# A change to a kernel

A Trainium2 kernel in raw Bass. Each change is traced through the code before it is run; then its result is given, and at the end why.

## The inputs

From the reference program:

~~~python
kernel_name = 'mk_decoder_postln_d1_seqx_r4_98a34b'
~~~

The reference program's inputs, by name, type and shape:

~~~text
x: float32 [4, 512, 256]
ctx_1024: float32 [4, 512, 256]
L0_attn_w_in: float32 [128, 256]
L0_attn_w_out: float32 [256, 128]
L0_attn_w_gate: float32 [256, 256]
L0_attn_b_gate: float32 [256]
L0_attn_log_decay: float32 [64]
L0_attn_frequency: float32 [64]
L0_attn_coupling: float32 [4, 16, 16]
L0_attn_w_mlp1: float32 [1024, 256]
L0_attn_b_mlp1: float32 [1024]
L0_attn_w_mlp2: float32 [256, 1024]
L0_attn_b_mlp2: float32 [256]
L0_attn_ln1_g: float32 [256]
L0_attn_ln1_b: float32 [256]
L0_attn_ln2_g: float32 [256]
L0_attn_ln2_b: float32 [256]
L0_xattn_wq_w: float32 [256, 256]
L0_xattn_wq_b: float32 [256]
L0_xattn_wk_w: float32 [256, 256]
L0_xattn_wk_b: float32 [256]
L0_xattn_wv_w: float32 [256, 256]
L0_xattn_wv_b: float32 [256]
L0_xattn_wo_w: float32 [256, 256]
L0_xattn_wo_b: float32 [256]
L0_ffn_Wr: float32 [48, 256]
L0_ffn_W1: float32 [48, 4, 256, 256]
L0_ffn_b1: float32 [48, 4, 256]
L0_ffn_W2: float32 [48, 4, 256, 64]
L0_ffn_b2: float32 [48, 4, 64]
~~~

## The kernel

This version passes the check below. Parts that the changes do not touch are left out, as marked.

~~~python
from contextlib import ExitStack
import numpy as np
import concourse.bass as bass
from concourse import mybir
F32 = mybir.dt.float32
BF16 = mybir.dt.bfloat16
U32 = mybir.dt.uint32
I32 = mybir.dt.int32
ALU = mybir.AluOpType
ACT = mybir.ActivationFunctionType
AX = mybir.AxisListType
P = 128
B, T, D = 4, 512, 256
TT = T // P
KT = D // P
NK = 64
C = 64
NCH = T // C
# ... lines 19 to 21 left out
NH, HD = 16, 16
GH = 4
# ... lines 24 to 32 left out
E, S = 48, 4
# ... lines 34 to 37 left out
RING = 6
# ... lines 39 to 54 left out
def _cut(tiles, cuts):
    banks = [(i, n, heads) for i in tiles
             for n, heads in enumerate(SHARED_Q[i], sum(len(q) for q in SHARED_Q[:i]))]
    return banks[:cuts[0]], banks[cuts[0]:cuts[1]], banks[cuts[1]:]
SCORED = [_cut(tiles, cuts) for tiles, cuts in zip(TILES_OF, CUTS)]
TASKS = {
# ... lines 61 to 68 left out
    (2, 3): ([], [("turn", 0, -1), ("turn", 1, -1)], [], []),
# ... lines 70 to 72 left out
IN_TIME = sorted((g + NG * -ahead, j, n, m, name, k, ahead) for (g, j), lists in TASKS.items()
                 for n, names in enumerate(lists) for m, (name, k, ahead) in enumerate(names))
HIDDEN = (4, 5, 0, 1)
TWO_PI_HI = 6.28125
TWO_PI_LO = 2 * np.pi - 6.28125
ROUND = 12582912.0
# ... lines 79 to 82 left out
class Signal:
    def __init__(self, sem, per, unit=1):
        self.s, self.per, self.unit = sem, per, unit
    def now(self, b, k):
        return (b * self.per + (self.per + k)) * self.unit
    def before(self, b, k):
        return (b * self.per + k) * self.unit
def build(nc, x, ctx_in, w_in, w_gate, w_out, coupling, w_mlp1, w_mlp2, w_q, w_kv, w_o, w_r,
# ... lines 91 to 94 left out
    pieces = nc.dram_tensor("pieces", (2, NPC, KT, P, T), BF16, kind="Internal").ap()
    stack = ExitStack()
    with stack:
        def sb(name, shape, dt=F32):
            return stack.enter_context(nc.sbuf_tensor(name, shape, dt))
        def sem(name):
            return stack.enter_context(nc.semaphore(name))
        def signal(name, per, unit=1):
            return Signal(sem(name), per, unit)
        PS = stack.enter_context(nc.psum_tensor("PS", [P, 8 * 512], F32))
        def bank(n, k=1):
            return PS[:, n * 512:(n + k) * 512]
        X = sb("X", [P, B * TT, D])
        Y = sb("Y", [P, B * TT, D])
        A = sb("arena", [P, ARENA])
# ... lines 110 to 112 left out
        cos_t = sb("cos_t", [P, C])
        sin_t = sb("sin_t", [P, C])
        sin_u = sb("sin_u", [P, C])
# ... lines 116 to 134 left out
        def carve(n):
            a = used[0]
            used[0] += n
            assert used[0] <= ARENA, used
            return A[:, a:a + n]
        wm1_s = carve(KT * MLP).rearrange("p (k n) -> p k n", k=KT)
        wm2_s = carve(MT * D).rearrange("p (k n) -> p k n", k=MT)
        xT2 = carve(KT * T).rearrange("p (k n) -> p k n", k=KT)
        xn = carve(TT * D).rearrange("p (t n) -> p t n", t=TT)
        wi_s = carve(KT * P).rearrange("p (k n) -> p k n", k=KT)
        wg_s = carve(KT * D).rearrange("p (k n) -> p k n", k=KT)
        wc_s = carve(D)
        wout_s = carve(D)
        hid = carve(MT * T).rearrange("p (k n) -> p k n", k=MT)
        mlp_end = used[0]
        cb_s = carve(P)
        decay = carve(T)
        rot = carve(T)
        rot2 = carve(T)
        ysc = carve(T)
        yc = carve(T)
        ys = carve(T)
        xT1 = carve(KT * T).rearrange("p (k n) -> p k n", k=KT)
        gz = carve(TT * D).rearrange("p (t n) -> p t n", t=TT)
# ... lines 159 to 167 stand in the diff
        QTs = carve(NH * T // 2).bitcast(BF16).rearrange("p (h n) -> p h n", h=NH)
        pbs = carve(2 * GH * T)
        pb = [pbs[:, n * GH * T:(n + 1) * GH * T].rearrange("p (h n) -> p h n", h=GH)
              for n in range(2)]
        oTs = carve(T)
        assert used[0] >= mlp_end
        aT = carve(KT * T).rearrange("p (k n) -> p k n", k=KT)
        Vb = carve(TT * NH * VW).rearrange("p (t h v) -> p t h v", t=TT, h=NH)
        prepared = used[0]
        kp = carve(NPC * KT * T // 2).bitcast(BF16).rearrange("p (c k n) -> p c k n", c=NPC, k=KT)
        kr = carve(KT * T).rearrange("p (k n) -> p k n", k=KT)
        cTs = [carve(KT * T).rearrange("p (k n) -> p k n", k=KT) for _ in range(2)]
# ... lines 180 to 190 left out
        assert NPC * KT * T // 2 + KT * T <= W1C
        used[0] = 0
        slot = [ring_a[:, n, :] for n in range(3)] + [A[:, prepared:prepared + W1C + W2C]]
        slot += [carve(W1C + W2C) for _ in range(3)]
        assert used[0] <= prepared <= ARENA - W1C - W2C
# ... lines 196 to 254 left out
        setup = sem("setup")
        trig = sem("trig")
        wc_mm = sem("wc_mm")
        x_in = signal("x_in", 1, 16)
        ln1 = signal("ln1", 2 * TT + TT)
        rs1 = signal("rs1", 2)
        xt1 = signal("xt1", 1)
        xe1 = signal("xe1", 2)
        beta = signal("beta", 2)
        rots = signal("rots", 6)
        gpre = signal("gpre", 1)
        gact = signal("gact", 1)
        yrot = signal("yrot", 4)
        hmm = signal("hmm", 1)
        hgs = signal("hgs", 1)
        res = signal("res", 3)
        ln2 = signal("ln2", 3 * TT)
        rs2 = signal("rs2", 2)
# ... lines 273 to 278 left out
        rs3 = signal("rs3", 2)
# ... lines 280 to 355 left out
        fout = sem("fout")
        stored = sem("stored")
        vset = sem("vset")
        pool_held = sem("pool_held")
        dve_held = sem("dve_held")
        offs = sem("offs")
        b2_in = sem("b2_in")
# ... lines 363 to 369 stand in the diff
            return bank(b - 1, 2).rearrange("p (t d) -> p t d", d=D)
        def logit_rows(b):
            return slice(64, P) if isinstance(b, int) and b >= 2 else slice(0, 64)
        def chain(p):
            return (p % 2, p // 2) if p < APART else (0, p - APART // 2)
        x_v = x.rearrange("b (t p) d -> b p t d", p=P)
        ctx_v = ctx_in.rearrange("b (k p) t -> b p k t", p=P)
# ... lines 377 to 381 left out
        def wide(ap, n):
            return ap.unsqueeze(1).to_broadcast([ap.shape[0], n, ap.shape[1]])
        spare_banks = [5, 7]
        score_banks, exp_banks = (0, 1, 2), (3, 4)
        def spare(k):
            return bank(spare_banks[k % 2])
        def slots(b, do, first=False, last=False):
            for g in range(NG):
                prev = (b, g - 1) if g > 0 else None if first else (b - 1, NG - 1)
                then = (b, g + 1) if g + 1 < NG else None if last else (b + 1, 0)
                for j in range(TT):
                    steps = [], [], [], []
                    for n, names in enumerate(TASKS.get((g, j), ())):
                        steps[n].extend((name, b + ahead, k) for name, k, ahead in names
                                        if not (first and ahead < 0 or last and ahead > 0))
# ... lines 397 to 399 left out
        late = [(name, 0, k) for *_, name, k, ahead in IN_TIME if name == "value" and ahead > 0]
        finish = [(name, B - 1, k) for *_, name, k, ahead in IN_TIME if ahead < 0]
        halves = (slice(0, NK), slice(NK, P)), (slice(NK, P), slice(0, NK))
        block = stack.enter_context(nc.Block())
        @block.sync
        def _(sp):
            sp.sem_inc(x_in.s, 16)
# ... lines 407 to 436 left out
            sp.wait_ge(consts, CONSTS)
            for a in range(1, 4):
                sp.dma_start(sums_all[a], wide(zrow[:], B * TT)).then_inc(zsum, 16)
            for g in c_in:
                sp.sem_inc(g.s, 16)
            sp.sem_inc(xs_in.s, 16)
            sp.sem_inc(x2o.s, 32)
            sp.sem_inc(k_out.s, 16)
            sp.sem_inc(q_out.s, 16)
            for g in kq_in:
                sp.sem_inc(g.s, NRD * 16)
# ... lines 448 to 460 left out
            def pieces_in(b, g, n, dst, runs, landed):
                heads = slice(GH * g, GH * g + GH)
                at = GH * (g % 2)
                if g == 0:
                    sp.wait_ge(landed.s, landed.now(b, 1))
                for r, c in enumerate(runs):
                    part = pieces[n, c, g // 2].rearrange("(d h) t -> d h t", d=HD)[:, at:at + GH, :]\
                        .rearrange("d h t -> d (h t)")
                    sp.dma_start(dst[HD * r:HD * r + HD, heads, :].rearrange("p h t -> p (h t)"),
                                 part).then_inc(kq_in[g].s, 16)
# ... lines 471 to 480 left out
            sp.wait_ge(ln2.s, ln2.now(B - 1, 3 * TT))
            sp.wait_ge(res.s, res.now(B - 1, 3))
# ... lines 483 to 522 left out
            for g in w1_ring + w2_ring + b_ring:
                sp.sem_inc(g.s, 16)
# ... lines 525 to 547 left out
            for b in range(B):
                tiles = slice(b * TT, (b + 1) * TT)
# ... lines 550 to 557 left out
                sp.dma_start(X[:, b * TT:(b + 1) * TT, :], sums_v[0, b]).then_inc(fin_in[b], 16)
            for b in range(B - 1):
                sp.wait_ge(fout, (b + 1) * TT)
                sp.dma_start(out_v[:, b * TT:(b + 1) * TT, :], X[:, b * TT:(b + 1) * TT, :])\
                    .then_inc(stored, 16)
            sp.wait_ge(fnorm, 2)
            sp.dma_start(out_v[:, B * TT - 2:B * TT, :], X[:, B * TT - 2:B * TT, :])\
                .then_inc(stored, 16)
# ... lines 566 to 573 stand in the diff
                ins.then_inc(consts, 1)
            def settle():
                pool.wait_ge(consts, step[0])
            const(pool.memset(ident[:], 0.0))
            const(pool.memset(identb[:], 0.0))
            const(pool.memset(causal[:], 0.0))
            const(pool.memset(mhalf[:], -0.5))
            const(pool.memset(zrow[:], 0.0))
            const(pool.memset(decay, 1.0))
            const(pool.iota(ph_i, pattern=[[1, C]], base=0, channel_multiplier=0))
# ... lines 584 to 591 left out
            const(pool.memset(decay.rearrange("p (n c) -> p n c", c=C)[:, :, C - 1:C], 0.0))
            def root(norm, rs, b, k):
                pool.wait_ge(norm.s, norm.now(b, k))
                pool.sem_inc(pool_held, 1)
                pool.tensor_scalar(ve[:], mv[:, :, 1], EPS, None, ALU.add).then_inc(rs.s, 1)
                pool.wait_ge(rs.s, rs.now(b, 1))
                pool.tensor_tensor(rstd[:], ve[:], mhalf[:], ALU.pow).then_inc(rs.s, 1)
            def rotated(b):
                pool.wait_ge(rots.s, rots.now(b, 6))
                pool.wait_ge(hmm.s, hmm.before(b, 1))
                y3 = ysc.rearrange("p (n c) -> p n c", c=C)
                pool.tensor_tensor(yc.rearrange("p (n c) -> p n c", c=C), y3,
                                   wide(cos_t[:], NCH), ALU.mult).then_inc(yrot.s, 1)
            def ahead(b):
                xb, yb = X[:, bass.ts(b, TT), :], Y[:, bass.ts(b, TT), :]
                pool.wait_ge(ln2.s, ln2.now(b, 3 * TT))
                pool.sem_inc(pool_held, 1)
                pool.tensor_tensor(xb, xb, yb, ALU.add).then_inc(res.s, 1)
                pool.wait_ge(res.s, res.now(b, 2))
                pool.wait_ge(rows_in, 16)
                pool.sem_inc(pool_held, 1)
                pool.tensor_tensor(xb, xb, wide(row[:, R_M2:R_M2 + D], TT), ALU.add)\
                    .then_inc(res.s, 1)
            def recurrence(b, then=True):
                rotated(b)
                if then:
                    root(ln1, rs1, b + 1, 2 * TT)
# ... lines 619 to 625 stand in the diff
            recurrence(B - 1, then=False)
            root(ln3, rs3, B - 2, 1 + 2 * TT)
            pool.wait_ge(b2_in, 16)
            for c in range(NPC):
                pool.tensor_copy(b2_p[:, c, :], b2_f).then_inc(b2_split, 1)
                pool.wait_ge(b2_split, 2 * c + 1)
                if c + 1 < NPC:
                    pool.tensor_tensor(b2_f, b2_f, b2_p[:, c, :], ALU.subtract)\
                        .then_inc(b2_split, 1)
                    pool.wait_ge(b2_split, 2 * c + 2)
            pool.wait_ge(hmm.s, hmm.now(B - 1, 1))
# ... lines 637 to 649 left out
            root(ln3, rs3, B - 1, 1 + 2 * TT)
            pool.wait_ge(rs3.s, rs3.now(B - 1, 2))
            for g in (xob, msk, rs4):
                pool.sem_inc(g.s, g.per)
            def with_bias(b):
                xb = X[:, bass.ts(b, TT), :]
                pool.wait_ge(xs_in.s, xs_in.now(b, 1))
                pool.sem_inc(pool_held, 1)
                pool.tensor_tensor(xb, xb, wide(row[:, R_O:R_O + D], TT), ALU.add)\
                    .then_inc(xob.s, 1)
            def pool_slot(b, g, j, prev, then, *steps):
                pool.wait_ge(exq.s, exq.now(b, g * NSH + FIRST[j] + len(SHARED[j])))
                pool.sem_inc(pool_held, 1)
# ... lines 663 to 666 left out
                for name, c, k in steps[0] + steps[1] + steps[2] + steps[3]:
                    if name == "bias":
                        with_bias(c)
                    elif name == "stats":
                        root(ln4, rs4, c, 2 + 2 * TT)
# ... lines 672 to 675 left out
            root(ln4, rs4, B - 1, 2 + 2 * TT)
            pool.sem_inc(six.s, six.per * six.unit)
# ... lines 678 to 680 left out
            pool.memset(off[64:P, :], float(B * T)).then_inc(offs, 1)
# ... lines 682 to 687 left out
            lo = slice(0, 64)
# ... lines 689 to 693 left out
            def gather(p, u, again=False):
                if again:
                    pool.wait_ge(xgt.s, xgt.now(p - RING, 1))
                    pool.sem_inc(pool_held, 1)
# ... lines 698 to 703 left out
            def scatter(p, u):
                pool.wait_ge(six.s, six.now(p, 1))
                pool.sem_inc(pool_held, 1)
                home, ahead = chain(p)
                if ahead > 0:
                    pool.wait_ge(scattered[home], 16 * ahead)
                pool.wait_ge(yws.s, p + 3)
                pool.sem_inc(pool_held, 1)
                pool.indirect_dma_start(
                    sums, bass.IndirectOffsetOnAxis(ap=sidx[u], axis=0), ye[u], None,
                    compute_op=ALU.add).then_inc(scattered[home], 16)
# ... lines 715 to 720 left out
            for n in range(2):
                pool.wait_ge(places_in, n + 1)
                pool.memset(far_off[64 * n:64 * n + 64, :], float(n * B * T + B * TT // 2))                    .then_inc(places_in, 1)
# ... lines 724 to 730 left out
            for b in range(2):
                tiles = slice(b * TT, (b + 1) * TT)
                pool.wait_ge(joined, b + 1)
                pool.wait_ge(home1_in[b], 16)
                pool.tensor_tensor(Y[:, tiles, :], Y[:, tiles, :], apart_sums[0][:, tiles, :],
                                   ALU.add).then_inc(three, 1)
            pool.wait_ge(three, 2)
            for b in range(B - 1):
                tiles = slice(b * TT, (b + 1) * TT)
                pool.wait_ge(fvar, (b + 1) * TT)
                pool.tensor_scalar(fve[:, tiles], fmv[:, tiles, 1], EPS, None, ALU.add)\
# ... lines 742 to 746 left out
                pool.tensor_tensor(fshift[:, tiles], fmv[:, tiles, 0], frstd[:, tiles], ALU.mult)\
                    .then_inc(froot, 1)
                pool.wait_ge(froot, 4 * b + 3)
                pool.tensor_scalar(fshift[:, tiles], fshift[:, tiles], -1.0, None, ALU.mult)\
                    .then_inc(froot, 1)
            last = slice((B - 1) * TT, B * TT)
# ... lines 753 to 756 left out
            pool.tensor_tensor(fshift[:, last], fshift[:, last], frstd[:, last], ALU.mult)\
                .then_inc(froot, 1)
        @block.vector
        def _(dve):
            for g in (ln1, rots, gpre, hgs, ln2, ln3):
                dve.sem_inc(g.s, g.per)
            step = [0]
            def link(ins):
                step[0] += 1
                ins.then_inc(setup, 1)
                dve.wait_ge(setup, step[0])
            def statistics(sig, src, first, b, k):
                tile = lambda t: src[:, first + t, :]
                dve.sem_inc(dve_held, 1)
# ... lines 771 to 773 left out
                dve.sem_inc(dve_held, 1)
                for t in range(TT):
                    dve.bn_aggr(mv[:, t, :], stats[:, t, :]).then_inc(sig.s, 1)
            def norm(sig, rs, src, dst, first, b, before=None):
# ... lines 778 to 781 left out
                for t in range(TT):
                    dve.tensor_scalar(dst(t), tile(t),
                                      mv[:, t, 0:1], rstd[:, t:t + 1],
                                      ALU.subtract, ALU.mult).then_inc(sig.s, 1)
            def ln_in(b):
                ln_in_statistics(b)
                ln_in_norm(b)
            def ln_in_statistics(b):
                dve.wait_ge(x_in.s, x_in.now(b, 1))
                statistics(ln1, X, b * TT, b, 0)
            def ln_in_norm(b):
                norm(ln1, rs1, X, lambda t: xn1[:, t, :], b * TT, b, (xt1.s, xt1.before(b, 1)))
            dve.wait_ge(x_in.s, x_in.now(0, 1))
            statistics(ln1, X, 0, 0, 0)
            dve.wait_ge(consts, CONSTS)
# ... lines 797 to 819 stand in the diff
                dve.wait_ge(beta.s, beta.now(b, 1))
                dve.tensor_tensor(rot.rearrange("p (n c) -> p n c", c=C), ps0,
                                  wide(cos_t[:], NCH), ALU.mult).then_inc(rots.s, 1)
                for to, at in halves:
                    dve.tensor_tensor(rot2.rearrange("p (n c) -> p n c", c=C)[to], ps0[at],
                                      wide(sin_u[at, :], NCH), ALU.mult).then_inc(rots.s, 1)
                dve.wait_ge(rots.s, rots.now(b, 3))
                dve.tensor_tensor(rot, rot, rot2, ALU.add).then_inc(rots.s, 1)
                dve.wait_ge(rots.s, rots.now(b, 4))
                dve.wait_ge(yrot.s, yrot.before(b, 3))
                dve.tensor_tensor_scan(ysc[:, ::-1], decay[:, ::-1], rot[:, ::-1], 0.0,
                                       ALU.mult, ALU.add).then_inc(rots.s, 1)
                dve.wait_ge(rots.s, rots.now(b, 5))
                first = ysc.rearrange("p (n c) -> p n c", c=C)[:, 1:, 0]
                dve.tensor_tensor(first, first, ps0[:, :NCH - 1, C - 1], ALU.add)\
                    .then_inc(rots.s, 1)
# ... lines 836 to 841 stand in the diff
            def turned_back(b):
                dve.wait_ge(yrot.s, yrot.now(b, 3))
                dve.tensor_tensor(yc, yc, ys, ALU.add).then_inc(yrot.s, 1)
            def gate_in(b):
                dve.wait_ge(beta.s, beta.now(b, 2))
                dve.wait_ge(w_gate_s, 32)
                dve.wait_ge(hgs.s, hgs.before(b, 1))
                dve.tensor_tensor(gz, bank(6, 2).rearrange("p (t n) -> p t n", t=TT),
                                  wide(row[:, R_GATE:R_GATE + D], TT), ALU.add)\
                    .then_inc(gpre.s, 1)
            def gate_out(b):
                dve.wait_ge(gact.s, gact.now(b, 1))
                dve.wait_ge(hmm.s, hmm.now(b, 1))
                dve.tensor_tensor(hg, bank(2, 2).rearrange("p (t n) -> p t n", t=TT), gz,
                                  ALU.mult).then_inc(hgs.s, 1)
            def residual(b):
                dve.wait_ge(hgs.s, hgs.now(b, 1))
                dve.tensor_tensor(Y[:, bass.ts(b, TT), :], X[:, bass.ts(b, TT), :], hg,
                                  ALU.add).then_inc(res.s, 1)
            def ln_mid(b):
                dve.wait_ge(res.s, res.now(b, 1))
                statistics(ln2, Y, b * TT, b, 0)
                norm(ln2, rs2, Y, lambda t: xn[:, t, :], b * TT, b, (xt2.s, xt2.before(b, 1)))
            def ln_out(b):
                dve.wait_ge(res.s, res.now(b, 3))
                dve.wait_ge(m2.s, m2.now(b, 1))
                xb = X[:, bass.ts(b, TT), :]
                dve.tensor_tensor(xb, bank(6, 2).rearrange("p (t n) -> p t n", t=TT), xb,
                                  ALU.add).then_inc(ln3.s, 1)
            def ln_out_norm(b):
                dve.wait_ge(ln3.s, ln3.now(b, 1))
                statistics(ln3, X, b * TT, b, 1)
                norm(ln3, rs3, X, lambda t: X[:, b * TT + t, :], b * TT, b)
            def recurrence(b, then=True):
                rotate(b)
                crossed(b)
                turned_back(b)
                gate_in(b)
                if then:
                    ln_in(b + 1)
# ... lines 882 to 891 stand in the diff
            residual(0)
            ln_mid(0)
            with dve.Fori(0, B - 2) as b:
                recurrence(b + 1)
                ln_out(b)
                ln_out_norm(b)
            recurrence(B - 1, then=False)
            ln_out(B - 2)
            ln_out_norm(B - 2)
            for g in (vev, ksd, qsd, mxs, mneg, odv, ln4):
                dve.sem_inc(g.s, g.per)
            dve.wait_ge(rows_in, 16)
            dve.tensor_reduce(own[SK:SX, :], ident[SK:SX, SK:SX]
                              .rearrange("p (h c) -> p h c", h=GH), AX.X, ALU.add)\
                .then_inc(owns, 1)
            dve.wait_ge(res.s, res.now(B - 1, 1))
            def rest(read, done, parts, left, bias):
                def step(b, m):
                    dve.wait_ge(read.s, read.now(b, m + 1))
                    dve.wait_ge(done.s, done.before(b, KT + 1))
                    dve.scalar_tensor_tensor(left[:, m, :], spare(m), vec[:, bias + m:bias + m + 1],
                                             parts[:, 0, m, :], ALU.add, ALU.subtract)\
                        .then_inc(done.s, 1)
                return step
            def last_piece(read, done, parts, left):
                def step(b, k):
                    dve.wait_ge(read.s, read.now(b, KT + 1))
                    dve.wait_ge(done.s, done.now(b, KT))
                    dve.tensor_tensor(parts[:, 2], left, parts[:, 1], ALU.subtract)\
                        .then_inc(done.s, 1)
                return step
            def dve_value(b, m):
# ... lines 924 to 927 left out
                for t in range(TT):
                    ins = dve.tensor_tensor(Vb[:, t, 8 * m:8 * m + 8, 0:HD],
                                            spare(m)[:, t * P:(t + 1) * P]
                                            .rearrange("p (h d) -> p h d", d=HD), bias, ALU.add)
                ins.then_inc(vev.s, 1)
            def maxima(group, banks):
                for i, u, heads in banks:
# ... lines 935 to 940 left out
                    dve.tensor_reduce(Mx[:, g % 2, i, heads[0]:heads[-1] + 1],
                                      bank(score_banks[(g * NSH + u) % 3])[:, 0:len(heads) * w]
                                      .rearrange("p (h n) -> p h n", h=len(heads)),
                                      AX.X, ALU.max).then_inc(mxs.s, 1)
            def negate(b, g):
# ... lines 946 to 948 left out
                dve.tensor_scalar(d[:, :, :, 0], m, -1.0, None, ALU.mult).then_inc(mneg.s, 1)
                dve.wait_ge(mneg.s, mneg.now(b, 4 * g + 1))
                dve.scalar_tensor_tensor(Mr[:], m, -1.0, d[:, :, :, 0], ALU.mult, ALU.subtract)\
                    .then_inc(mneg.s, 1)
                dve.scalar_tensor_tensor(d[:, :, :, 1], m, -1.0, d[:, :, :, 0], ALU.mult,
                                         ALU.subtract).then_inc(mneg.s, 1)
                dve.wait_ge(mneg.s, mneg.now(b, 4 * g + 3))
                dve.tensor_tensor(d[:, :, :, 2], Mr[:], d[:, :, :, 1], ALU.subtract)\
                    .then_inc(mneg.s, 1)
            def divide(b, g):
# ... lines 959 to 964 left out
                dve.tensor_tensor(
                    otok[:, :, g * GH * HD:(g + 1) * GH * HD]
                    .rearrange("p t (h v) -> p t h v", h=GH), o[:, :, :, 0:HD],
                    rden[:].unsqueeze(3).to_broadcast([P, TT, GH, HD]), ALU.mult)\
                    .then_inc(odv.s, 1)
            def dve_output(b, m):
# ... lines 971 to 974 left out
                dve.tensor_tensor(x2b[:, 2 * m:2 * m + 2, :],
                                  spare(m).rearrange("p (t n) -> p t n", t=2),
                                  X[:, bass.ds(b * TT + 2 * m, 2), :], ALU.add).then_inc(ln4.s, 1)
# ... lines 978 to 1020 left out
            for m in range(2):
# ... lines 1022 to 1026 left out
                pair = slice(2 * m, 2 * m + 2)
                dve.tensor_tensor(x2b[:, pair, :], bank(m).rearrange("p (t n) -> p t n", t=2),
                                  X[:, (B - 1) * TT + 2 * m:(B - 1) * TT + 2 * m + 2, :], ALU.add)\
# ... lines 1030 to 1039 left out
            for g in (hed, hbs, yws):
                dve.sem_inc(g.s, g.per)
# ... lines 1042 to 1053 left out
            lo = slice(0, 64)
            tile_of = far_v
            then(dve.tensor_scalar(tile_of, top_i, float(1 / P), 0.5 / P - 0.5, ALU.mult, ALU.add))
            then(dve.tensor_scalar(tile_of, tile_of, ROUND, ROUND, ALU.add, ALU.subtract))
            then(dve.scalar_tensor_tensor(top_f, tile_of, 1.0 / (B * TT) - P, top_i, ALU.mult,
                                          ALU.add))
            then(dve.tensor_scalar(far_i[lo, :], top_f[64:P, ::-1], 0.5, None, ALU.add))
            then(dve.tensor_tensor(sel_i[lo, :], top_f[lo, :], far_i[lo, :], ALU.subtract))
            dve.wait_ge(far_in, 1)
            then(dve.tensor_tensor(pick[lo, :], top_v[lo, :], near_v[lo, :], ALU.is_ge))
            then(dve.tensor_tensor(sel_i[lo, :], sel_i[lo, :], pick[lo, :], ALU.mult))
            then(dve.tensor_tensor(sel_i[lo, :], sel_i[lo, :], far_i[lo, :], ALU.add))
            assert steps[0] == CHOSEN, steps
            then(dve.tensor_tensor(sel_v[lo, :], top_v[lo, :], near_v[lo, :], ALU.max))
            then(dve.tensor_scalar(smx[lo, 1:2], top_v[lo, 0:1], near_v[lo, CAP - 1:CAP], -1.0,
                                   ALU.max, ALU.mult))
            assert steps[0] == SHIFTED, steps
            rows_at = bank(0)[:, 32:32 + NP]
            dve.wait_ge(icm, 1)
            then(dve.tensor_scalar(icol, rows_at, float(B * TT), None, ALU.mult))
            assert steps[0] == ROWS, steps
            dve.wait_ge(offs, 4)
            then(dve.tensor_scalar(jcf, rows_at, float(B * TT), off, ALU.mult, ALU.add))
            apart = jcf.rearrange("p (n a) -> p n a", a=2)[:, 0:APART // 2, 1]
            then(dve.tensor_scalar(apart, apart, float(2 * B * T), None, ALU.add))
# ... lines 1079 to 1081 left out
            then(dve.tensor_scalar(sel_v[lo, :], sel_v[lo, :], smx[lo, 3:4], None, ALU.mult))
            assert steps[0] == WEIGHED, steps
            dve.wait_ge(icm, 2)
            then(dve.tensor_copy(wcol, bank(0)[:, 0:NP]))
            assert steps[0] == TOPK, steps
            dve.wait_ge(b1_in, 16)
            def second_half(p):
                dve.wait_ge(h1m.s, h1m.now(p, 2))
                dve.wait_ge(htm.s, htm.before(p, 2))
                dve.tensor_copy(HB[:, 512:1024], bank(2)).then_inc(hed.s, 1)
            def hidden_bias(p):
                for a in range(2):
# ... lines 1094 to 1096 left out
                    dve.tensor_tensor(
                        hb[:, a * 512:(a + 1) * 512].rearrange("p (c n) -> p c n", c=8),
                        bank(3 + a).rearrange("p (c n) -> p c n", c=8),
                        b1_s[:, bass.ds(p, 1), 4 * a:4 * a + 4, :]
                        .rearrange("p e c a -> p (e c a)").unsqueeze(2).to_broadcast([P, 8, CAP]),
                        ALU.add).then_inc(hbs.s, 1)
            def weigh(p, u, free):
# ... lines 1104 to 1106 left out
                dve.tensor_scalar(ye[u % RING], bank(5 + u % 2)[:, 0:D], wcol[:, bass.ds(p, 1)],
                                  None, ALU.mult).then_inc(yws.s, 1)
            def choose(p):
# ... lines 1110 to 1112 left out
                for h, first in enumerate((off, far_off)):
                    half = slice(h * B * TT // 2, (h + 1) * B * TT // 2)
                    dve.tensor_scalar(chosen[p - NP + KEPT][:, half, :], places, first,
                                      jcf[:, p:p + 1], ALU.add, ALU.is_equal).then_inc(hot, 1)
            def join(b):
                dve.wait_ge(apart_in[b], 32)
                part = [m[:, b * TT:(b + 1) * TT, :] for m in apart_sums]
                dve.tensor_tensor(part[0], part[0], part[1], ALU.add).then_inc(joined, 1)
# ... lines 1121 to 1132 left out
            for u in range(RING):
                p = NP - RING + u
                home, ahead = chain(p - RING)
                if p + 1 < NP:
                    second_half(p + 1)
                weigh(p, u, (scattered[home], 16 * (ahead + 1)))
# ... lines 1139 to 1144 left out
            def four(b):
                tiles = slice(b * TT, (b + 1) * TT)
# ... lines 1147 to 1151 left out
                dve.tensor_tensor(X[:, tiles, :], X[:, tiles, :], Y[:, tiles, :], ALU.add)\
# ... lines 1153 to 1163 left out
            dve.tensor_tensor(x0, x0, bank(0, 2), ALU.add).then_inc(fsum, 1)
# ... lines 1165 to 1172 left out
            last = slice((B - 1) * TT, B * TT)
            dve.wait_ge(fvar, B * TT)
            dve.tensor_scalar(fve[:, last], fmv[:, last, 1], EPS, None, ALU.add).then_inc(flast, 1)
            dve.tensor_scalar(fshift[:, last], fmv[:, last, 0], -1.0, None, ALU.mult)\
                .then_inc(flast, 1)
            dve.wait_ge(froot, 4 * (B - 1) + 1)
            for t in range(B * TT - 2, B * TT):
                dve.tensor_scalar(X[:, t, :], final_sum(B - 1, t % TT), fmv[:, t, 0:1],
                                  frstd[:, t:t + 1], ALU.subtract, ALU.mult).then_inc(fnorm, 1)
        @block.scalar
        def _(act):
            for g in (xe1, gact, xe2, silu):
                act.sem_inc(g.s, g.per)
            act.dma_start(vec[:], vecs).then_inc(w_vec, 16)
            act.dma_start(cb_s, coupling).then_inc(w_mix, 16)
            act.dma_start(wout_s, w_out).then_inc(w_mix, 16)
            act.dma_start(row[:, R_GATE:R_GATE + D],
# ... lines 1190 to 1195 stand in the diff
                for k in range(KT):
                    act.activation(xT[:, k, :], bank(at + k), ACT.Identity,
                                   bias=vec[:, be + k:be + k + 1],
                                   scale=vec[:, g + k:g + k + 1]).then_inc(xe.s, 1)
            def turned_1(b):
                turned(xT1, xt1, xe1, (beta.s, beta.before(b, 2)), V_G1, V_B1, b, 4)
            def turned_2(b):
                turned(xT2, xt2, xe2, (m1.s, m1.before(b, MT)), V_G2, V_B2, b, 0)
            def sigmoid(b):
                act.wait_ge(gpre.s, gpre.now(b, 1))
                act.activation(gz, gz, ACT.Sigmoid).then_inc(gact.s, 1)
            def hidden(b, tiles):
                for m in tiles:
                    act.wait_ge(m1.s, m1.now(b, m + 1))
                    act.wait_ge(m2.s, m2.before(b, 1))
# ... lines 1211 to 1220 stand in the diff
            with act.Fori(0, B - 2) as b:
                hidden(b, range(4))
                sigmoid(b + 1)
                hidden(b, range(4, MT))
                turned_1(b + 2)
                turned_2(b + 1)
            hidden(B - 2, range(4))
# ... lines 1228 to 1230 left out
            for g in (xte, ksa, qsa, nte, exq, oev, o2e, x2e, lge):
                act.sem_inc(g.s, g.per)
            act.wait_ge(res.s, res.now(B - 1, 1))
            def plain(written, read, dst):
                def step(b, k):
                    act.wait_ge(written.s, written.now(b, k + 1))
                    act.activation(dst[:, k, :], spare(k), ACT.Copy).then_inc(read.s, 1)
                return step
            def first_piece(made, read, sent, parts, bias):
                def step(b, m):
# ... lines 1241 to 1244 left out
                return step
            def middle_piece(done, read, parts, left):
                def step(b, k):
                    act.wait_ge(done.s, done.now(b, KT))
                    act.activation(parts[:, 1], left, ACT.Copy).then_inc(read.s, 1)
                return step
            def act_logits(b, k):
                act.wait_ge(lgm.s, lgm.now(b, 1))
                at = b % 2 if isinstance(b, int) else b
                act.activation(LG2[logit_rows(b), bass.ts(at, T)], spare(0)[logit_rows(b), :],
                               ACT.Copy).then_inc(lge.s, 1)
            def minus_max(b, g):
                act.wait_ge(ntp.s, ntp.now(b, g + 1))
                for m in range(2):
                    act.activation(QTs[SK:SX, GH * g + 2 * m:GH * g + 2 * m + 2, :],
                                   wide(spare(0).bitcast(BF16)[SK:SX, 0:T], 2), ACT.Copy)\
                        .then_inc(nte.s, 1)
            def exponentials(b, g, j):
                w = T - j * P
                t = g * TT + j
                for n, heads in enumerate(SHARED[j], FIRST[j]):
# ... lines 1266 to 1269 left out
                    act.activation(
                        pb[j % 2][:, heads[0]:heads[-1] + 1, 0:w],
                        bank(exp_banks[(g * NSH + n) % 2])[:, 0:len(heads) * w]
                        .rearrange("p (h n) -> p h n", h=len(heads)),
                        ACT.Exp, scale=float(HD) ** -0.5).then_inc(exq.s, 1)
                    yield n - FIRST[j] + 1
            def group_out(b, g):
                act.wait_ge(otp.s, otp.now(b, g) if g > 0 else otp.before(b, NG))
                act.wait_ge(pvs.s, pvs.now(b, TT * (g + 1)))
                act.activation(oTs, bank(6), ACT.Copy).then_inc(oev.s, 1)
            act_steps = {"query_in": plain(xtp, xte, aT),
# ... lines 1281 to 1284 left out
                         "heads": plain(o2t, o2e, oT2), "turn": plain(x2t, x2e, x2T),
# ... lines 1286 to 1314 left out
            act_do([("heads", B - 1, 1), ("turn", B - 1, 0), ("logits", B - 1, 0)])
            for g in (xge, hea, gel):
                act.sem_inc(g.s, g.per)
# ... lines 1318 to 1320 left out
            def tokens(p):
                act.wait_ge(xgt.s, xgt.now(p, 1))
                act.wait_ge(h1m.s, h1m.before(p, 2))
                act.activation(xgT.rearrange("p k n -> p (k n)"), bank(0)[:, 0:KT * P], ACT.Copy)\
                    .then_inc(xge.s, 1)
            def first_half(p):
                act.wait_ge(h1m.s, h1m.now(p, 1))
                act.wait_ge(htm.s, htm.before(p, 1))
                act.activation(HB[:, 0:512], bank(1), ACT.Copy).then_inc(hea.s, 1)
# ... lines 1330 to 1352 left out
            for b in range(B - 1):
                act.wait_ge(froot, 4 * b + 4)
                for t in range(b * TT, (b + 1) * TT):
                    xt = X[:, t, :] if b == 0 else final_sum(b, t % TT)
                    act.activation(X[:, t, :], xt, ACT.Identity,
                                   bias=fshift[:, t:t + 1],
                                   scale=frstd[:, t:t + 1]).then_inc(fout, 1)
            act.wait_ge(froot, 4 * (B - 1) + 2)
            for t in range((B - 1) * TT, B * TT - 2):
                act.activation(X[:, t, :], final_sum(B - 1, t % TT), ACT.Identity,
                               bias=fshift[:, t:t + 1], scale=frstd[:, t:t + 1]).then_inc(fout, 1)
# ... lines 1364 to 1367 left out
        def _(pe):
            for g in (xt1, beta, hmm, xt2, m1, m2):
                pe.sem_inc(g.s, g.per)
            def run_idle(n, at):
                for _ in range(n):
                    pe.matmul(bank(at), identb[:], wide(ident[:].bitcast(BF16), 2), start=True,
                              stop=True, skip_group_check=True)
            def turn(ln, xt, src, b, at, read):
                pe.wait_ge(*read)
                for t in range(TT):
                    pe.wait_ge(ln.s, ln.now(b, 2 * TT + t + 1))
                    for j in range(KT):
                        mm = pe.transpose(bank(at + j)[:, t * P:(t + 1) * P],
                                          src[:, t, j * P:(j + 1) * P], ident[:])
                mm.then_inc(xt.s, 1)
            def turn_1(b):
                turn(ln1, xt1, xn1, b, 4, (silu.s, silu.before(b - 1, MT)))
            def turn_2(b):
                turn(ln2, xt2, xn, b, 0, (xe2.s, xe2.before(b, KT)))
            def project(b, free=None):
                pe.wait_ge(xe1.s, xe1.now(b, KT))
                pe.wait_ge(hgs.s, hgs.before(b, 1))
                for k in range(KT):
                    mm = pe.matmul(bank(2), wi_s[:, k, :], xT1[:, k, :],
# ... lines 1392 to 1395 left out
                for t in range(TT):
                    for k in range(KT):
                        mm = pe.matmul(PS[:, 6 * 512 + t * D:6 * 512 + (t + 1) * D],
                                       xT1[:, k, t * P:(t + 1) * P], wg_s[:, k, :],
                                       start=(k == 0), stop=(k == KT - 1))
                mm.then_inc(beta.s, 1)
            def mix(b):
                pe.wait_ge(yrot.s, yrot.now(b, 4))
                for t in range(TT):
# ... lines 1405 to 1410 stand in the diff
                    pe.wait_ge(silu.s, silu.before(b, MT + m - 3) if m < 4 else silu.now(b, m - 3))
                    for k in range(KT):
                        mm = pe.matmul(bank(HIDDEN[m % 4]), wm1_s[:, k, m * P:(m + 1) * P],
                                       xT2[:, k, :], start=(k == 0), stop=(k == KT - 1))
                    mm.then_inc(m1.s, 1)
            def shrink(b, tiles):
                pe.wait_ge(silu.s, silu.now(b, MT))
                for t in tiles:
                    for m in range(MT):
                        mm = pe.matmul(PS[:, 6 * 512 + t * D:6 * 512 + (t + 1) * D],
# ... lines 1421 to 1424 left out
            pe.wait_ge(consts, CONSTS)
            run_idle(11, 1)
            turn(ln1, xt1, xn1, 0, 4, (silu.s, MT))
            pe.wait_ge(w_mix, 32)
            pe.matmul(bank(0)[:, 0:D], cb_s, wout_s, start=True, stop=True).then_inc(wc_mm, 1)
            run_idle(3, 1)
            pe.wait_ge(w_in_s, 16)
# ... lines 1432 to 1439 stand in the diff
            turn_2(0)
            pe.wait_ge(w_mlp, 32)
            with pe.Fori(0, B - 2) as b:
                expand(b, range(MT))
                mix(b + 1)
                pe.wait_ge(gpre.s, gpre.now(b + 1, 1))
                shrink(b, range(TT))
# ... lines 1447 to 1450 left out
            mix(B - 1)
# ... lines 1452 to 1454 left out
            for g in (xtp, kpr, qpr, vpr, smm, ntp, stm, pvs, otp, o2t, omm, x2t, lgm):
                pe.sem_inc(g.s, g.per)
# ... lines 1457 to 1500 left out
            def scores(group, banks):
                for i, u, heads in banks:
# ... lines 1503 to 1510 left out
                    o = bank(score_banks[(g * NSH + u) % 3])
                    pe.matmul(o[:, 0:len(heads) * w].rearrange("p (h n) -> p h n", h=len(heads))
                              [:, :, i * P:w], identb[:], wide(causal[:], len(heads)),
                              start=True, stop=False, skip_group_check=True)
                    for a, h in enumerate(heads):
                        mm = pe.matmul(o[:, a * w:(a + 1) * w],
                                       QTs[0:SK, g * GH + h, i * P:(i + 1) * P],
                                       KTs[0:SK, g * GH + h, 0:w], start=False, stop=True,
                                       skip_group_check=True)
# ... lines 1520 to 1527 left out
            def shifted(b, g, j):
                w = T - j * P
                for n, heads in enumerate(SHARED[j], FIRST[j]):
# ... lines 1531 to 1536 left out
                    for a, h in enumerate(heads):
                        mm = pe.matmul(bank(exp_banks[(g * NSH + n) % 2])[:, a * w:(a + 1) * w],
# ... lines 1539 to 1542 left out
            def values(b, g, j):
# ... lines 1544 to 1548 left out
                for h in range(GH):
                    mm = pe.matmul(bank(6)[VW * h:VW * (h + 1), j * P:T], Vb[:, j, g * GH + h, :],
# ... lines 1551 to 1575 left out
            pe_steps = {"query_in": pe_query_in, "key": pe_key,
                        "query": pe_query, "value": pe_value, "heads": pe_heads,
                        "output": pe_output, "turn": pe_turn, "logits": pe_logits}
# ... lines 1579 to 1582 left out
            def output_half(k):
# ... lines 1584 to 1586 left out
                for m in range(2):
                    for t in range(2):
                        mm = pe.matmul(bank(m)[:, t * D:(t + 1) * D],
                                       oT2[:, k, (2 * m + t) * P:(2 * m + t + 1) * P],
                                       wo_s[:, k, :], start=(k == 0 and t == 0), stop=(k == 1),
                                       skip_group_check=True)
                    if k == 1:
                        mm.then_inc(omm.s, 1)
            def pe_slot(b, g, j, prev, then, *steps):
                shares = SCORED[j] if then is not None else ([], [], [])
                of = len(SHARED[j])
                for n, _ in enumerate(shifted(b, g, j)):
# ... lines 1599 to 1660 left out
            for g in (xgt, h1m, htm, y2m):
                pe.sem_inc(g.s, g.per)
# ... lines 1663 to 1665 left out
            for a in range(2):
                half = slice(32 * a, 32 * a + 32)
                mm = pe.matmul(bank(0)[CAP * a:CAP * a + CAP, 32:64], sel_i[half, :],
# ... lines 1669 to 1672 left out
            for a in range(2):
                half = slice(32 * a, 32 * a + 32)
                mm = pe.matmul(bank(0)[CAP * a:CAP * a + CAP, 0:32], sel_v[half, :],
# ... lines 1676 to 1680 left out
            def tokens(p, u, r):
                pe.wait_ge(gathered[u], 16 * (r + 1))
                pe.wait_ge(xge.s, xge.before(p, 1))
                for k in range(KT):
                    mm = pe.transpose(bank(0)[:, k * P:(k + 1) * P],
                                      xg[u][:, k * P:(k + 1) * P], ident[:])
                mm.then_inc(xgt.s, 1)
            def first(p, u, r):
                pe.wait_ge(xge.s, xge.now(p, 1))
                pe.wait_ge(w1_ring[u].s, w1_ring[u].now(r, 1))
                for n in range(2):
                    pe.wait_ge((hea, hed)[n].s, (hea, hed)[n].before(p, 1))
                    for k in range(KT):
                        for e in range(2):
                            mm = pe.matmul(bank(1 + n)[CAP * e:CAP * (e + 1), :],
# ... lines 1696 to 1699 left out
            def across(p):
                for a in range(2):
                    pe.wait_ge((hea, hed)[a].s, (hea, hed)[a].now(p, 1))
                    pe.wait_ge(hbs.s, hbs.before(p, a + 1))
                    for c in range(4):
                        n = 4 * a + c
                        mm = pe.transpose(bank(3 + a)[:, c * P:(c + 1) * P],
                                          HB[:, n * P:(n + 1) * P], ident[:])
                    mm.then_inc(htm.s, 1)
            def second(p, u, r, weights=None):
                pe.wait_ge(b_ring[u].s, b_ring[u].now(r, 1))
                y = bank(5 + u % 2)
# ... lines 1712 to 1715 left out
                pe.matmul(y[:, 0:D], pair_of, b2_s[u], start=True, stop=False,
                          skip_group_check=True)
                for sl in range(S):
                    for m in range(M2 // P):
                        c = sl * (M2 // P) + m
                        for e in range(2):
                            mm = pe.matmul(y[CAP * e:CAP * (e + 1), sl * KO:(sl + 1) * KO],
                                           hb[:, c * P + CAP * e:c * P + CAP * (e + 1)],
                                           w2_of[v][:, e, sl, m, :], start=False,
                                           stop=(m == M2 // P - 1), skip_group_check=True)
                mm.then_inc(y2m.s, 1)
            def kept_part(p, tile):
                b, t = tile // TT, tile % TT
                opens = p == NP - KEPT and t % 2 == 0
                return pe.matmul(final_sum(b, t), chosen[p - NP + KEPT][:, tile, :], ye[p % RING],
                                 start=opens, stop=(tile < TT and p == NP - 1), skip_group_check=True)
# ... lines 1732 to 1827 left out
~~~

## The check

Each version is built for the chip and then run in the instruction-level simulator with its race detector on. The run must end, and the outputs must be finite and agree with the reference within bounds. A version can fail by a data race, a semaphore race, a deadlock, NaN or inf, wrong values, a read of memory that it has not written, or a refusal by the build. The simulator fills memory that was never written with NaN and refuses most reads of bytes that still belong to an earlier tile.

## Change 1, to the kernel above

~~~diff
--- before.py
+++ after.py
@@ -159,9 +159,8 @@
         hg = carve(TT * D).rearrange("p (t n) -> p t n", t=TT)
         ph_i = carve(C).bitcast(I32)
         ph = carve(C)
-        ph_n = carve(C)
-        ph_m = carve(C)
         mag = carve(1)
+        early_sin = carve(1)
         xn1 = carve(TT * D).rearrange("p (t n) -> p t n", t=TT)
         used[0] = 0
         KTs = carve(NH * T // 2).bitcast(BF16).rearrange("p (h n) -> p h n", h=NH)
@@ -363,7 +362,7 @@
         b2_split = sem("b2_split")
         b2_out = sem("b2_out")
         VALUES, CHOSEN, SHIFTED, ROWS, WEIGHED, TOPK = 22, 31, 33, 34, 39, 40
-        CONSTS, SETUP = 11, 20
+        CONSTS, SETUP, ANGLES = 11, 10, 9
         def final_sum(b, t):
             at = bank(SUMS_IN[b][t // 2])
             return at[:, (t % 2) * D:(t % 2 + 1) * D]
@@ -566,8 +565,9 @@
             sp.wait_ge(stored, 16 * (B + 1))
         @block.gpsimd
         def _(pool):
-            for g in (rs1, yrot, res, rs2, rs3):
+            for g in (rs1, res, rs2, rs3):
                 pool.sem_inc(g.s, g.per)
+            pool.sem_inc(yrot.s, yrot.per + 1)
             step = [0]
             def const(ins):
                 step[0] += 1
@@ -619,7 +619,9 @@
                 root(ln2, rs2, b, 2 * TT)
                 ahead(b)
             root(ln1, rs1, 0, 2 * TT)
-            recurrence(0)
+            root(ln1, rs1, 1, 2 * TT)
+            root(ln2, rs2, 0, 2 * TT)
+            ahead(0)
             with pool.Fori(0, B - 2) as b:
                 recurrence(b + 1)
                 root(ln3, rs3, b, 1 + 2 * TT)
@@ -797,23 +799,23 @@
             dve.wait_ge(w_vec, 16)
             link(dve.tensor_copy(ph, ph_i))
             link(dve.tensor_scalar(ph, ph, vec[:, V_FRQ:V_FRQ + 1], None, ALU.mult))
-            def phase(turn, dst):
-                link(dve.tensor_scalar(ph_n, ph, float(1 / (2 * np.pi)), turn, ALU.mult, ALU.add))
-                link(dve.tensor_scalar(ph_n, ph_n, ROUND, None, ALU.add))
-                link(dve.tensor_scalar(ph_n, ph_n, ROUND, None, ALU.subtract))
-                link(dve.scalar_tensor_tensor(ph_m, ph_n, -TWO_PI_HI, ph, ALU.mult, ALU.add))
-                link(dve.scalar_tensor_tensor(ph_m, ph_n, -TWO_PI_LO, ph_m, ALU.mult, ALU.add))
-                link(dve.tensor_scalar(ph_m, ph_m, 2 * np.pi * turn, 3.1415925, ALU.add, ALU.min))
-                link(dve.tensor_scalar(dst, ph_m, -3.1415925, None, ALU.max))
+            turns, angle = rot2[:, 0:2 * C], rot2[:, 2 * C:4 * C]
+            sine, cosine = slice(0, C), slice(C, 2 * C)
+            for at, turn in (sine, 0.0), (cosine, 0.25):
+                link(dve.tensor_scalar(turns[:, at], ph, float(1 / (2 * np.pi)), turn, ALU.mult,
+                                       ALU.add))
+            link(dve.tensor_scalar(turns, turns, ROUND, ROUND, ALU.add, ALU.subtract))
             norm(ln1, rs1, X, lambda t: xn1[:, t, :], 0, 0, (xt1.s, xt1.before(0, 1)))
-            phase(0.0, rot[:, 0:C])
-            phase(0.25, rot[:, C:2 * C])
-            dve.wait_ge(trig, 3)
+            by_turn = lambda m: m.rearrange("p (n c) -> p n c", c=C)
+            link(dve.scalar_tensor_tensor(by_turn(angle), by_turn(turns), -TWO_PI_HI, wide(ph, 2),
+                                          ALU.mult, ALU.add))
+            link(dve.scalar_tensor_tensor(angle, turns, -TWO_PI_LO, angle, ALU.mult, ALU.add))
+            link(dve.tensor_scalar(angle[:, cosine], angle[:, cosine], 0.5 * np.pi, None, ALU.add))
+            link(dve.tensor_scalar(ys[:, 0:2 * C], angle, 3.1415925, -3.1415925, ALU.min,
+                                   ALU.max))
+            assert step[0] == ANGLES, step
+            dve.wait_ge(trig, 1)
             link(dve.tensor_scalar(decay, decay, mag, None, ALU.mult))
-            link(dve.tensor_scalar(sin_t[0:NK, :], sin_t[0:NK, :], -1.0, None, ALU.mult))
-            link(dve.tensor_scalar(sin_u[:], sin_t[:], -1.0, None, ALU.mult))
-            dve.wait_ge(wc_mm, 1)
-            link(dve.tensor_copy(wc_s, bank(0)[:, 0:D]))
             assert step[0] == SETUP, step
             def rotate(b):
                 ps0 = bank(2).rearrange("p (n c) -> p n c", c=C)
@@ -836,6 +838,14 @@
             def crossed(b):
                 dve.wait_ge(rots.s, rots.now(b, 6))
                 y3, ys3 = (m.rearrange("p (n c) -> p n c", c=C) for m in (ysc, ys))
+                for to, at in halves:
+                    dve.tensor_tensor(ys3[to], y3[at], wide(sin_t[at, :], NCH), ALU.mult)\
+                        .then_inc(yrot.s, 1)
+            def both_parts(b):
+                dve.wait_ge(rots.s, rots.now(b, 6))
+                y3, yc3, ys3 = (m.rearrange("p (n c) -> p n c", c=C) for m in (ysc, yc, ys))
+                dve.tensor_tensor(yc3, y3, wide(cos_t[:], NCH), ALU.mult).then_inc(yrot.s, 1)
+                dve.wait_ge(trig, 7)
                 for to, at in halves:
                     dve.tensor_tensor(ys3[to], y3[at], wide(sin_t[at, :], NCH), ALU.mult)\
                         .then_inc(yrot.s, 1)
@@ -882,10 +892,10 @@
                 gate_out(b)
                 residual(b)
                 ln_mid(b)
+            ln_in_statistics(1)
+            dve.wait_ge(trig, 5)
             rotate(0)
-            crossed(0)
-            ln_in_statistics(1)
-            turned_back(0)
+            both_parts(0)
             gate_in(0)
             ln_in_norm(1)
             gate_out(0)
@@ -1190,6 +1200,8 @@
                           rows[:, R_GATE:R_GATE + D].to_broadcast([P, D])).then_inc(w_gate_s, 16)
             act.wait_ge(w_vec, 16)
             act.activation(mag, vec[:, V_DEC:V_DEC + 1], ACT.Sigmoid).then_inc(trig, 1)
+            act.wait_ge(trig, 1)
+            act.activation(early_sin, mag, ACT.Sin).then_inc(trig, 1)
             def turned(xT, xt, xe, used, g, be, b, at):
                 act.wait_ge(xt.s, xt.now(b, 1))
                 act.wait_ge(*used)
@@ -1211,10 +1223,15 @@
                     act.activation(hid[:, m, :], bank(HIDDEN[m % 4]), ACT.Silu,
                                    bias=vec[:, V_BM + m:V_BM + m + 1]).then_inc(silu.s, 1)
             turned_1(0)
-            act.wait_ge(setup, 9)
-            act.activation(sin_t[:], rot[:, 0:C], ACT.Sin).then_inc(trig, 1)
-            act.wait_ge(setup, 16)
-            act.activation(cos_t[:], rot[:, C:2 * C], ACT.Sin).then_inc(trig, 1)
+            act.wait_ge(setup, ANGLES)
+            act.activation(cos_t[:], ys[:, C:2 * C], ACT.Sin).then_inc(trig, 1)
+            upper, lower = slice(0, NK), slice(NK, P)
+            for dst, plus, minus in (sin_u, upper, lower), (sin_t, lower, upper):
+                act.activation(dst[plus, :], ys[plus, 0:C], ACT.Sin).then_inc(trig, 1)
+                act.activation(dst[minus, :], ys[minus, 0:C], ACT.Sin, scale=-1.0)\
+                    .then_inc(trig, 1)
+            act.wait_ge(wc_mm, 1)
+            act.activation(wc_s, bank(0)[:, 0:D], ACT.Copy).then_inc(wc_mm, 1)
             sigmoid(0)
             turned_1(1)
             turned_2(0)
@@ -1405,6 +1422,15 @@
                     mm = pe.matmul(PS[:, 2 * 512 + t * D:2 * 512 + (t + 1) * D],
                                    yc[:, t * P:(t + 1) * P], wc_s, start=True, stop=True)
                 mm.then_inc(hmm.s, 1)
+            def mix_parts(b):
+                for n, part in enumerate((yc, ys)):
+                    pe.wait_ge(yrot.s, yrot.now(b, 2 + 2 * n))
+                    for t in range(TT):
+                        mm = pe.matmul(PS[:, 2 * 512 + t * D:2 * 512 + (t + 1) * D],
+                                       part[:, t * P:(t + 1) * P], wc_s,
+                                       start=(n == 0 and t % 2 == 0), stop=(n == 1),
+                                       skip_group_check=True)
+                mm.then_inc(hmm.s, 1)
             def expand(b, tiles):
                 pe.wait_ge(xe2.s, xe2.now(b, KT))
                 for m in tiles:
@@ -1432,8 +1458,8 @@
             pe.wait_ge(w_gate_s, 32)
             project(0)
             run_idle(8, 1)
-            pe.wait_ge(setup, SETUP)
-            mix(0)
+            pe.wait_ge(wc_mm, 2)
+            mix_parts(0)
             turn(ln1, xt1, xn1, 1, 4, (xe1.s, xe1.now(0, KT)))
             run_idle(5, 1)
             project(1)
~~~

### Trace

1. Hunks in order.
 - The arena drops `ph_n` and `ph_m` (64 columns each) and gains `early_sin` (1 column), so `xn1` moves down 127 columns.
 - Constants become `SETUP=10`, `ANGLES=9`.
 - Pool's initial increment of `yrot` becomes 5. Pool loses `rotated(0)` but keeps three calls of batch 0.
 - DVE builds both angles at once in `rot2`, clamps them into `ys[:, 0:128]`, and loses the sign flips and the `wc_s` copy.
 - `both_parts` is new, and `ln_in_statistics(1)` moves ahead of `rotate(0)`.
 - ACT gains `early_sin`, five Sin activations in place of two, and the `wc_s` copy.
 - PE gains `mix_parts(0)` on banks 2 and 3, behind `wc_mm` 2.

2. Arena. The first phase shrinks by 127 columns, so `used[0] <= ARENA` holds more easily. The two one-column carves leave every fp32 operand element aligned. Only `xn1` changes its aliasing with the later layout. The DMAs that fill `cTs` are in left-out lines, so their waits cannot be read. The compute writers printed there start after `res.now(B - 1, 1)`, when `xn1` is finished. No printed line shows a fault.

3. Count of `link`. `ph` copy 1, frequency multiply 2, two turn multiplies 3 and 4, rounding 5. `norm` uses no link. The high part is 6, the low part 7, the add of pi/2 is 8 and the clamp 9, which is `ANGLES`. The decay multiply is 10, which is `SETUP`. Both asserts hold. Every link waits for its own completion, so each read after write in `rot2` is ordered, as the Vector engine page demands of same-engine dependencies.

4. Shapes and values. `rot2` has 512 columns; `turns` is 0:128 and `angle` is 128:256. `by_turn` gives [128,2,64], and `wide(ph, 2)` gives the same shape. `turns` is rounded by `ROUND, ROUND, ALU.add, ALU.subtract`, a form also used for `tile_of` in the passing code; each stage is an fp32 ALU. The old path rounded ph/2pi + turn, subtracted n*2pi and added 2pi*turn. The new one does the same, with 0.5pi added only to the cosine half. The clamp to ±3.1415925 is unchanged, and a scale of -1 keeps the argument in that range.

5. Signs. The old code ended with `sin_t` = -sin on 0:64 and +sin on 64:128, and `sin_u` as its negative. The new tuple `(sin_u, upper, lower)` gives +sin on 0:64 and -sin on 64:128. `(sin_t, lower, upper)` gives +sin on 64:128 and -sin on 0:64. These agree.

6. Are the `trig` counts right? `mag` makes 1, `early_sin` 2, `cos_t` 3, `sin_u` 4 and 5, `sin_t` 6 and 7. DVE reads `mag` after 1. `early_sin` reads `mag` after ACT's own wait for 1. `rotate(0)` reads `cos_t` and `sin_u` after `dve.wait_ge(trig, 5)`, and `both_parts` reads `sin_t` after 7. All increments come from ACT, so one sequence meets each wait. Pool first reads `cos_t` in `rotated(1)` behind `rots.now(1, 6)`, which DVE reaches only after these waits.

7. Does anyone overwrite `ys` while ACT reads it? The five Sins read `ys` after setup 9. The next write is in `both_parts`, after `dve.wait_ge(trig, 7)`, which counts the last read. `rotate(0)` rewrites `rot2`, which ACT does not read. That hazard is closed.

8. `yrot` by number, with per 4. Pool adds 5. `rotate(0)` waits for `before(0,3)` = 3, met by that increment alone, since DVE's own come later. `both_parts(0)` takes it to 6 with `yc`, then 7 and 8 with `ys`. `mix_parts` waits for `now(0,2)` = 6, then `now(0,4)` = 8. DVE's three increments cannot reach 6 without Pool's 5. For b=1, `before(1,3)` = 7 is already met; is the second `ys` multiply still reading `ysc` then? DVE has passed `gate_out(0)`, which waits for `hmm.now(0,1)`, and PE gives that only after `yrot` 8. `rotated(1)` makes 9 and `crossed(1)` adds 2, giving 11 = `now(1,3)`; `turned_back` gives 12 = `now(1,4)`. For b=3 the base is 16 and the final value 20 = `now(3,4)`.

9. Reuse of `yc` and `ys`. `rotated(1)` waits for `hmm.before(1,1)` = 2, which is `hmm.now(0,1)`, so PE has read both parts. `crossed(1)` writes `ys` on DVE after `gate_out(0)` saw the same 2. `both_parts` reads `ysc` after `rots.now(0,6)`.

10. PSUM in `mix_parts`. Does writing bank 2 at `yrot` 6 meet DVE's read of it? The last read is the carry add with `ps0[:, :NCH - 1, C - 1]`, which makes `rots` 12, and `both_parts` waits for that before its first increment. In bank 2, t=0 starts and clears the whole bank; t=1 finds clear bits and overwrites. The PSUM page describes exactly this: `first_mm` on only the first matmul, with disjoint columns. t=2 and t=3 do the same in bank 3. Pass n=1 has start False everywhere and adds `ys` times `wc_s`. The sum equals (`yc` + `ys`) times `wc_s`. `hmm` rises on the last matmul, and matmuls complete in order.

11. `wc_s` hand-over. PE makes `wc_mm` 1, ACT waits for 1, copies bank 0 and makes 2, and PE waits for 2 before reading `wc_s`. PE's idle matmuls between use bank 1, and `turn_2(0)` rewrites bank 0 only after that wait. An fp32 ACT read of PSUM into SBUF is legal, and the Sin outputs on partitions 64:128 match their inputs' partitions. Their SBUF operands need no PSUM rule.

12. Is there a cycle? ACT's setup 9 needs DVE's `norm` for batch 0, which needs Pool's `root(ln1, rs1, 0, ...)`, the first call. DVE then waits for `trig` 1 (early), x_in for batch 1, `trig` 5, and `beta` from `project(0)`, which needs only `turned_1(0)` and weights. ACT's `wc_mm` 1 comes from PE before `project(0)`. Pool's `root(ln1, rs1, 1, ...)` needs `ln1` 32, made by the moved statistics; it no longer waits for `rots`. `root(ln2, 0)` and `ahead(0)` need `ln_mid(0)`, which follows `gate_out(0)`. `sigmoid(0)` comes after the ACT copy, and nothing ahead of it needs `gact`. The chain ends.

13. Does the earlier `ln_in_statistics(1)` disturb `mv` or `rstd`? `norm` for batch 0 has waited for Pool's `rs1`, so Pool has read `mv`; DVE's reads precede in its FIFO, with several settled links between. Pool rewrites `rstd` only at `ln1` 32, which includes batch 0's four norm increments.

14. Weighing. No count, sign, bank or hazard disagrees. The riskiest new access is the clamp's use of `ys` as the Sin input just before `both_parts` overwrites it, closed by `dve.wait_ge(trig, 7)`. Next comes the split accumulation in banks 2 and 3, closed by `start=(n == 0 and t % 2 == 0)`. What remains is the shifted `xn1` against unseen DMA waits. The forecast is that the version passes.

Verdict before the run: it passes the check (chance of passing: 88 in 100).

### Result

The version passed the check. It also gave the right result on a Trainium2 chip.

## Why change 1 passed

A near version failed with a data race:

~~~text
RaceCondition: Single-core race (core 0)
WRITE(arena) without proper synchronization with prior op READ(arena) which is Activation instruction #13, but this WRITE is only synchronized with Activation instructions through #11.
Prior Instruction I-3291 : ACT Activation out=[dt.float32@sin_t_set:[[64, 64], [1, 64]]] in=[dt.float32@arena_set+12160:[[21120, 64], [1, 64]], 0, -1, 0] func=ActivationFunctionType.Sin  update:S[trig]++1
Current Instruction I-1513 : DVE TensorTensor wait:S[beta]>=3 out=[dt.float32@arena_set+12160:[[21120, 128], [1, 512]]] in=[dt.float32@PS_set+1024:[[4096, 128], [1, 512]], dt.float32@cos_t_set:[[64, 128], [0, 8], [1, 64]]] op=AluOpType.mult  update:S[rots]++1
~~~

From that version to this one:

~~~diff
--- before.py
+++ after.py
@@ -812,5 +812,5 @@
             link(dve.scalar_tensor_tensor(angle, turns, -TWO_PI_LO, angle, ALU.mult, ALU.add))
             link(dve.tensor_scalar(angle[:, cosine], angle[:, cosine], 0.5 * np.pi, None, ALU.add))
-            link(dve.tensor_scalar(rot[:, 0:2 * C], angle, 3.1415925, -3.1415925, ALU.min,
+            link(dve.tensor_scalar(ys[:, 0:2 * C], angle, 3.1415925, -3.1415925, ALU.min,
                                    ALU.max))
             assert step[0] == ANGLES, step
@@ -1225,9 +1225,9 @@
             turned_1(0)
             act.wait_ge(setup, ANGLES)
-            act.activation(cos_t[:], rot[:, C:2 * C], ACT.Sin).then_inc(trig, 1)
+            act.activation(cos_t[:], ys[:, C:2 * C], ACT.Sin).then_inc(trig, 1)
             upper, lower = slice(0, NK), slice(NK, P)
             for dst, plus, minus in (sin_u, upper, lower), (sin_t, lower, upper):
-                act.activation(dst[plus, :], rot[plus, 0:C], ACT.Sin).then_inc(trig, 1)
-                act.activation(dst[minus, :], rot[minus, 0:C], ACT.Sin, scale=-1.0)\
+                act.activation(dst[plus, :], ys[plus, 0:C], ACT.Sin).then_inc(trig, 1)
+                act.activation(dst[minus, :], ys[minus, 0:C], ACT.Sin, scale=-1.0)\
                     .then_inc(trig, 1)
             act.wait_ge(wc_mm, 1)
~~~

The tightest place is the buffer that carries the two angles from DVE to ACT. Five Sin activations read it and raise `trig` from 2 to 7. DVE starts `rotate(0)` after only `dve.wait_ge(trig, 5)`, while the two `sin_t` activations (`trig` 6 and 7) may still be reading. `rotate(0)` writes `rot`, `rot2` and `ysc`, but not `ys`. The first rewrite of `ys` is in `both_parts(0)`, after `dve.wait_ge(trig, 7)`, so every Sin has finished.

The near version differs only in keeping the angles in `rot[:, 0:2 * C]`. Its message names the `sin_t` Sin (`sin_t_set`, Activation instruction #13) as the reader. The writer is the first multiply of `rotate(0)`, with `wait:S[beta]>=3` and 512 columns at `arena_set+12160`, which is `rot`. DVE was ordered only through Activation #11, the last of the three that the wait for 5 covers.

The code's waits and the message decide this: a buffer that one engine reads may be overwritten by another only after a wait that covers its last reader, directly or through another engine's wait.

The split product also holds. `start=(n == 0 and t % 2 == 0)` clears each of banks 2 and 3 once, and later matmuls overwrite or add as the PSUM page states. The version also gave the right result on the chip.

The trace in hindsight. The forecast was right. Step 7 decided it: it asked whether `ys` is overwritten while ACT reads it, and closed that with `dve.wait_ge(trig, 7)`, the order the near version lacked for `rot`. Step 6 supplied the counts 3, 4 and 5, 6 and 7. Recounted, `yrot` 5, 6, 8, 11, 12 and 20, `ln1` 32, `hmm` 2, `ANGLES` 9 and `SETUP` 10 all hold. One sentence of step 2 is false: `xn1` is not the only buffer that changes its aliasing, since `mag` followed `ph_m` and now moves down 128 columns. No fault came of it. Step 2 also rested partly on left-out lines, the DMA waits for `cTs` beside the shifted `xn1`; the pass settles that doubt for the run made.

To carry over. When a wait is split so that a consumer starts after only some of a producer's results, check that nothing written between the early and the full wait is a buffer the remaining producer instructions still read.
